# Cross-attention followed by a top-2 mixture-of-experts feed-forward block

A Trainium2 kernel in raw Bass, and a series of changes to it. Each change is traced through the code, then its result is given.

Each engine runs one straight program, and counting semaphores order the engines against each other. The tensor engine transposes keys, queries, probabilities and activations and runs all matmuls into eight PSUM banks that are reused from phase to phase; the scalar and vector engines evacuate them and do normalisation, softmax and routing. Expert weights are split into a high part by the vector engine (`weight_high`) and a low part by GpSimd (`low_parts`), each raising a per-tensor count by one for each expert, and `three_passes` multiplies the high and low parts. The expert loop computes `hidden(n)` chunks and, `LAG` steps later, `project(n)`, with three PSUM banks and four SBUF buffers for the hidden activations. Weighted expert outputs, the last expert's apart, are summed into `acc`, which reuses a slice of `pT`; the sum and the last expert's output are then turned back and added to the residual.

## The inputs

The reference program's inputs, by name, type and shape:

~~~text
x: float32 [2, 256, 128]
ctx_1024: float32 [2, 512, 128]
L0_xattn_scale_factor: float32 [1]
L0_xattn_dropout_p: float32 [1]
L0_ffn_g1: float32 [128]
L0_ffn_be1: float32 [128]
L0_ffn_mix_w: float32 [128, 128]
L0_ffn_mix_b: float32 [128]
L0_ffn_g2: float32 [128]
L0_ffn_be2: float32 [128]
L0_ffn_router_w: float32 [128, 8]
L0_ffn_w1: float32 [8, 128, 512]
L0_ffn_b1: float32 [8, 512]
L0_ffn_w2: float32 [8, 512, 128]
L0_ffn_b2: float32 [8, 128]
~~~

## The kernel

This version passes the check below.

~~~python
from contextlib import ExitStack
import concourse.bass as bass
from concourse import mybir
F32 = mybir.dt.float32
F32R = mybir.dt.float32r
I32 = mybir.dt.int32
ALU = mybir.AluOpType
ACT = mybir.ActivationFunctionType
AX_X = mybir.AxisListType.X
P = 128
EPS = 1e-5
TOP_K = 2
RSQRT_C = 0.9185584209116459
RSQRT_K = 0.27141074355784134 * (1 - 1.9e-7)
RSQRT_A1, RSQRT_A0 = -4.253164463819023, 5.291916161234017
RSQRT_B1, RSQRT_B0 = -0.9063260470190041, 1.713536060778617
def xattn_moe_kernel(nc: bass.Bass, x, ctx_kv, g1, be1, mix_w, mix_b, g2, be2, router_w, w1, b1, w2, b2, out):
    B, S, D = x.shape
    SK = ctx_kv.shape[1]
    E, _, F = w1.shape
    T = B * S // P
    TB = S // P
    KC = SK // P
    FC = F // P
    N = B * S
    Q_STEP = S // KC
    QR = B * KC
    assert D == P and KC == 4 and N == 512 and B == 2
    NCH = E * FC
    H_BANKS = 3
    H_BUFS = 4
    LAG = 3
    ROWS = NCH + 4
    G1, BE1, G2, BE2 = (slice(NCH + i, NCH + i + 1) for i in range(4))
    x_tok = x.rearrange("b (n p) d -> p (b n) d", p=P)
    x_scale_rows = x.rearrange("b (j s) d -> (b j) s d", s=Q_STEP)[:, 0, :]
    out_tok = out.rearrange("b (n p) d -> p (b n) d", p=P)
    kv_tok = ctx_kv.rearrange("b (n p) d -> b p n d", p=P)
    w1_view = w1.rearrange("e d f -> d e f")
    w2_view = w2.rearrange("e (c p) d -> p e c d", p=P)
    weight_rows = nc.dram_tensor("weight_rows", [E, N], F32, kind="Internal").ap()
    with ExitStack() as stack:
        def sb(name, shape, dt=F32):
            return stack.enter_context(nc.sbuf_tensor(name, shape, dt))
        def sem(name):
            return stack.enter_context(nc.semaphore(name))
        bank = [stack.enter_context(nc.psum_tensor(f"bank{i}", [P, 512], F32)) for i in range(8)]
        kT_ps, prep_ps, scale_ps, qT_ps = [bank[3], bank[4]], bank[0], [bank[1], bank[2]], [bank[5], bank[6]]
        score_ps = [bank[7], bank[3], bank[4], bank[5]]
        pT_ps = [(bank[1], bank[2]), (bank[6], bank[7]), (bank[3], bank[1]), (bank[4], bank[5])]
        attn_ps = [bank[2], bank[6], bank[3], bank[4]]
        x1T_ps, mix_ps = [bank[7], bank[1], bank[5], bank[2]], bank[0]
        n2T_ps, logit_ps = [bank[6], bank[3]], bank[4]
        hid_ps, y_ps = [bank[5], bank[7], bank[1]], [bank[0], bank[2]]
        weightT_ps, b2_ps = bank[6], bank[3]
        last_y_ps, accT_ps, last_yT_ps = [bank[2], bank[3]], [bank[4], bank[6]], [bank[0], bank[5]]
        ident = sb("ident", [P, P])
        centering = sb("centering", [P, P])
        row_select = sb("row_select", [QR, QR, P])
        xs = sb("xs", [P, T, D])
        xrows = sb("xrows", [QR, D])
        kv = sb("kv", [P, B, KC, D])
        const_rows = sb("const_rows", [ROWS, P])
        const_cols = sb("const_cols", [P, ROWS])
        mixw = sb("mixw", [P, D])
        mixw1 = sb("mixw1", [P, D])
        mixwg = sb("mixwg", [P, D])
        mixwc = sb("mixwc", [P, D])
        be1_wide = sb("be1_wide", [P, P])
        mixb = sb("mixb", [P, D])
        be1_mixed = sb("be1_mixed", [P, D])
        mix_const = sb("mix_const", [P, D])
        routw = sb("routw", [P, E])
        b2s = sb("b2s", [E, D])
        w1s = sb("w1s", [P, E, F])
        w2s = sb("w2s", [P, E, FC, D])
        w1h = sb("w1h", [P, E, F], F32R)
        w1l = sb("w1l", [P, E, F], F32R)
        w2h = sb("w2h", [P, E, FC, D], F32R)
        w2l = sb("w2l", [P, E, FC, D], F32R)
        stats = sb("stats", [P, T + 1, 6])
        meanvar = sb("meanvar", [P, T + 1, 2])
        var_eps = sb("var_eps", [P, 2 * T])
        guess = sb("guess", [P, 2 * T])
        guess_k = sb("guess_k", [P, 2 * T])
        square = sb("square", [P, 2 * T])
        ratio = sb("ratio", [P, 2 * T])
        quad_a = sb("quad_a", [P, 2 * T])
        quad_b = sb("quad_b", [P, 2 * T])
        rstd0 = sb("rstd0", [P, T + 1])
        rstd1 = sb("rstd1", [P, 2 * T])
        rstd2 = sb("rstd2", [P, T])
        xc = sb("xc", [P, T, D])
        qn = sb("qn", [P, T, D])
        qrows = sb("qrows", [QR, D])
        qT = sb("qT", [P, N])
        kT = sb("kT", [P, B, SK])
        kTs = sb("kTs", [P, B, SK])
        negmax = sb("negmax", [P, T])
        probs = sb("probs", [P, T, SK])
        probsum = sb("probsum", [P, T])
        probrec = sb("probrec", [P, T])
        pT = sb("pT", [P, T, SK])
        x1 = sb("x1", [P, T, D])
        x1T = sb("x1T", [P, T, P])
        x1c = sb("x1c", [P, T, D])
        z = sb("z", [P, T, D])
        zb = sb("zb", [P, T, D])
        x2 = sb("x2", [P, T, D])
        x2c = sb("x2c", [P, T, D])
        u2 = sb("u2", [P, T, D])
        resid = sb("resid", [P, T, D])
        resid_acc = sb("resid_acc", [P, T, D])
        n2T = sb("n2T", [P, N])
        n2h = sb("n2h", [P, N], F32R)
        n2l = sb("n2l", [P, N], F32R)
        negtop = sb("negtop", [P, T])
        lshift = sb("lshift", [P, T, E])
        gate = sb("gate", [P, T, 2 * E])
        gate_rest = sb("gate_rest", [P, T, 2 * E])
        gate_sum = sb("gate_sum", [P, T])
        gate_rec = sb("gate_rec", [P, T])
        top8 = sb("top8", [P, T, 8])
        wanted = sb("wanted", [P, T, 8])
        picked = sb("picked", [P, T, E])
        weight = sb("weight", [P, T, E])
        weightT = sb("weightT", [E, N])
        weight_all = sb("weight_all", [P, E, N])
        hid, y_part, acc = probs, pT[:, 0:2], pT[:, 2]
        hidh = sb("hidh", [P, H_BUFS, N], F32R)
        hidl = sb("hidl", [P, H_BUFS, N], F32R)
        result = sb("result", [P, T, D])
        warm = sb("warm", [P, 1])
        xrows_in, x_in, kv_in = sem("xrows_in"), [sem(f"x_in{b}") for b in range(B)], [sem(f"kv_in{b}") for b in range(B)]
        rows_in, mixw_in, mixb_in, routw_in, b2_in = (sem(n) for n in ("rows_in", "mixw_in", "mixb_in", "routw_in", "b2_in"))
        w1_in = [sem(f"w1_in{e}") for e in range(E)]
        w2_in = [sem(f"w2_in{e}") for e in range(E)]
        pool_step, ident_ready, center_ready, select_ready, mixw1_ready, mix_const_ready, warm_set = (
            sem(n) for n in ("pool_step", "ident_ready", "center_ready", "select_ready", "mixw1_ready", "mix_const_ready", "warm_set"))
        const_tp, const_ready, mixwg_ready, be1_ready, prep_mm, mixwc_ready, be1_mixed_ready = (
            sem(n) for n in ("const_tp", "const_ready", "mixwg_ready", "be1_ready", "prep_mm", "mixwc_ready", "be1_mixed_ready"))
        dve_step = sem("dve_step")
        kT_tp, kT_ready, rstd0_ready, xc_ready, qrows_ready, scale_mm, kTs_ready, qn_dve, qn_act, qT_tp, qT_ready = (
            sem(n) for n in ("kT_tp", "kT_ready", "rstd0_ready", "xc_ready", "qrows_ready", "scale_mm", "kTs_ready", "qn_dve",
                             "qn_act", "qT_tp", "qT_ready"))
        score_ready, negmax_ready, prob_ready, pT_tp, pT_act, pT_dve, attn_ready, x1_ready = (
            sem(n) for n in ("score_ready", "negmax_ready", "prob_ready", "pT_tp", "pT_act", "pT_dve", "attn_ready", "x1_ready"))
        x1T_tp, x1T_ready, mix_ready, x1c_ready, rstd1_ready, z_ready, zb_ready, zb_dve, x2_ready = (
            sem(n) for n in ("x1T_tp", "x1T_ready", "mix_ready", "x1c_ready", "rstd1_ready", "z_ready", "zb_ready", "zb_dve", "x2_ready"))
        x2c_ready, rstd2_ready, u2_dve, u2_act, u2_tp, n2T_ready, n2h_ready, n2l_ready, resid_ready = (
            sem(n) for n in ("x2c_ready", "rstd2_ready", "u2_dve", "u2_act", "u2_tp", "n2T_ready", "n2h_ready", "n2l_ready", "resid_ready"))
        logit_ready, lshift_ready, gate_ready, pads_ready, weight_ready, weightT_tp, weightT_ready = (
            sem(n) for n in ("logit_ready", "lshift_ready", "gate_ready", "pads_ready", "weight_ready", "weightT_tp", "weightT_ready"))
        weights_out, spread_in, b2_ready = sem("weights_out"), [sem(f"spread_in{e}") for e in range(E)], sem("b2_ready")
        w1h_ready, w2h_ready, w1l_ready, w2l_ready = (sem(n) for n in ("w1h_ready", "w2h_ready", "w1l_ready", "w2l_ready"))
        hid_mm, hid_ready, hidh_ready, hidl_ready, hid_used, y_part_ready, acc_ready = (
            sem(n) for n in ("hid_mm", "hid_ready", "hidh_ready", "hidl_ready", "hid_used", "y_part_ready", "acc_ready"))
        last_y_ready, last_part_ready, acc_tp, resid_acc_ready, last_yT_tp, result_ready, out_done = (
            sem(n) for n in ("last_y_ready", "last_part_ready", "acc_tp", "resid_acc_ready", "last_yT_tp", "result_ready", "out_done"))
        block = stack.enter_context(nc.Block())
        def tok(b):
            return slice(b * S, (b + 1) * S)
        def flat(tile, b):
            return tile[:, b * TB:(b + 1) * TB].rearrange("p t d -> p (t d)")
        @block.sync
        def _(sp):
            sp.dma_start(xrows[:], x_scale_rows).then_inc(xrows_in, 16)
            for b in range(B):
                sp.dma_start(xs[:, b * TB:(b + 1) * TB], x_tok[:, b * TB:(b + 1) * TB]).then_inc(x_in[b], 16)
            for b in range(B):
                sp.dma_start(kv[:, b], kv_tok[b]).then_inc(kv_in[b], 16)
            sp.dma_start(const_rows[0:NCH, :], b1.rearrange("e (c p) -> (e c) p", p=P)).then_inc(rows_in, 16)
            for i, v in enumerate((g1, be1, g2, be2)):
                sp.dma_start(const_rows[NCH + i:NCH + i + 1, :], v.rearrange("(o d) -> o d", o=1)).then_inc(rows_in, 16)
            sp.dma_start(mixw[:], mix_w).then_inc(mixw_in, 16)
            for e in range(E):
                sp.dma_start(w1s[:, e], w1_view[:, e]).then_inc(w1_in[e], 16)
                sp.dma_start(w2s[:, e], w2_view[:, e]).then_inc(w2_in[e], 16)
                if e == 0:
                    sp.dma_start(mixb[:], mix_b.partition_broadcast(P)).then_inc(mixb_in, 16)
                    sp.dma_start(routw[:], router_w).then_inc(routw_in, 16)
                    sp.dma_start(b2s[:], b2).then_inc(b2_in, 16)
            sp.wait_ge(weightT_ready, 1)
            sp.dma_start(weight_rows, weightT[:]).then_inc(weights_out, 16)
            sp.wait_ge(weights_out, 16)
            for e in range(E):
                sp.dma_start(weight_all[:, e, :], weight_rows[e, :].partition_broadcast(P)).then_inc(spread_in[e], 16)
            for half in range(2):
                sp.wait_ge(result_ready, half + 1)
                sp.dma_start(out_tok[:, half * TB:(half + 1) * TB], result[:, half * TB:(half + 1) * TB]).then_inc(out_done, 16)
            sp.wait_ge(out_done, 32)
        @block.gpsimd
        def _(pool):
            nc.gpsimd.memset(ident[:], 0.0).then_inc(pool_step, 1)
            pool.wait_ge(pool_step, 1)
            nc.gpsimd.affine_select(out=ident[:], in_=ident[:], compare_op=ALU.not_equal, fill=1.0, base=0,
                                    pattern=[[-1, P]], channel_multiplier=1).then_inc(ident_ready, 1)
            nc.gpsimd.memset(row_select[:], 0.0).then_inc(pool_step, 1)
            pool.wait_ge(pool_step, 2)
            nc.gpsimd.affine_select(out=row_select[:], in_=row_select[:], compare_op=ALU.not_equal, fill=1.0, base=0,
                                    pattern=[[-1, QR], [0, P]], channel_multiplier=1).then_inc(select_ready, 1)
            pool.wait_ge(ident_ready, 1)
            nc.gpsimd.tensor_scalar(centering[:], ident[:], -1.0 / D, None, ALU.add).then_inc(center_ready, 1)
            pool.wait_ge(mixw_in, 16)
            nc.gpsimd.tensor_tensor(mixw1[:], mixw[:], ident[:], ALU.add).then_inc(mixw1_ready, 1)
            def low_parts(e):
                pool.wait_ge(w1h_ready, e + 1)
                nc.gpsimd.tensor_tensor(w1l[:, e], w1s[:, e], w1h[:, e].bitcast(F32), ALU.subtract).then_inc(w1l_ready, 1)
                pool.wait_ge(w2h_ready, e + 1)
                nc.gpsimd.tensor_tensor(w2l[:, e], w2s[:, e], w2h[:, e].bitcast(F32), ALU.subtract).then_inc(w2l_ready, 1)
            low_parts(0)
            pool.wait_ge(mixb_in, 16)
            pool.wait_ge(be1_mixed_ready, 1)
            nc.gpsimd.tensor_tensor(mix_const[:], be1_mixed[:], mixb[:], ALU.add).then_inc(mix_const_ready, 1)
            low_parts(1)
            pool.wait_ge(mix_const_ready, 1)
            for i in range(TB, T):
                pool.wait_ge(z_ready, i - TB + 1)
                nc.gpsimd.tensor_tensor(zb[:, i], z[:, i], mix_const[:], ALU.add).then_inc(zb_ready, 1)
            for i in range(T):
                pool.wait_ge(x2_ready, i + 1)
                nc.gpsimd.tensor_tensor(resid[:, i], x1[:, i], x2[:, i], ALU.add).then_inc(resid_ready, 1)
            for e in range(E - 2):
                if e + 2 < E:
                    low_parts(e + 2)
                if e:
                    pool.wait_ge(y_part_ready, e + 1)
                    pool.wait_ge(acc_ready, e)
                    nc.gpsimd.tensor_tensor(acc, acc, y_part[:, e % 2], ALU.add).then_inc(acc_ready, 1)
        @block.scalar
        def _(act):
            act.wait_ge(warm_set, 1)
            nc.scalar.activation(warm[:], warm[:], ACT.Exp)
            def keys_turned(b):
                act.wait_ge(kT_tp, b + 1)
                nc.scalar.copy(kT[:, b], kT_ps[b][:]).then_inc(kT_ready, 1)
            keys_turned(0)
            act.wait_ge(rstd0_ready, 1)
            act.wait_ge(xc_ready, T)
            for i in range(TB, T):
                nc.scalar.activation(qn[:, i], xc[:, i], ACT.Copy, scale=rstd0[:, i:i + 1]).then_inc(qn_act, 1)
            for b in range(B):
                act.wait_ge(qT_tp, b + 1)
                nc.scalar.copy(qT[:, tok(b)], qT_ps[b][:, 0:S]).then_inc(qT_ready, 1)
                if b == 0:
                    keys_turned(1)
            act.wait_ge(const_tp, 1)
            nc.scalar.copy(const_cols[:], prep_ps[:, 0:ROWS]).then_inc(const_ready, 1)
            act.wait_ge(const_ready, 1)
            act.wait_ge(mixw1_ready, 1)
            nc.scalar.activation(mixwg[:], mixw1[:], ACT.Copy, scale=const_cols[:, G1]).then_inc(mixwg_ready, 1)
            nc.scalar.activation(be1_wide[:], ident[:], ACT.Identity, bias=const_cols[:, BE1], scale=0.0).then_inc(be1_ready, 1)
            def softmax(i):
                act.wait_ge(negmax_ready, i + 1)
                nc.scalar.activation(probs[:, i], score_ps[i][:], ACT.Exp, bias=negmax[:, i:i + 1],
                                     accum_out=probsum[:, i:i + 1]).then_inc(prob_ready, 1)
            def half_pT(i):
                act.wait_ge(pT_tp, i + 1)
                nc.scalar.copy(pT[:, i, 0:256], pT_ps[i][0][:, 0:256]).then_inc(pT_act, 1)
            def x1_turned(i):
                act.wait_ge(x1T_tp, i + 1)
                nc.scalar.copy(x1T[:, i], x1T_ps[i][:, 0:P]).then_inc(x1T_ready, 1)
            softmax(0)
            softmax(1)
            half_pT(0)
            act.wait_ge(prep_mm, 1)
            nc.scalar.copy(mixwc[:], prep_ps[:, 0:D]).then_inc(mixwc_ready, 1)
            nc.scalar.copy(be1_mixed[:], prep_ps[:, D:2 * D]).then_inc(be1_mixed_ready, 1)
            softmax(2)
            half_pT(1)
            softmax(3)
            half_pT(2)
            x1_turned(0)
            half_pT(3)
            for i in range(1, T):
                x1_turned(i)
            act.wait_ge(rstd1_ready, 1)
            act.wait_ge(x1c_ready, T)
            for i in range(TB, T):
                nc.scalar.activation(z[:, i], x1c[:, i], ACT.Copy, scale=rstd1[:, T + i:T + i + 1]).then_inc(z_ready, 1)
            act.wait_ge(rstd2_ready, 1)
            act.wait_ge(x2c_ready, T)
            for i in range(TB, T):
                nc.scalar.activation(u2[:, i], x2c[:, i], ACT.Copy, scale=rstd2[:, i:i + 1]).then_inc(u2_act, 1)
            for b in range(B):
                act.wait_ge(u2_tp, b + 1)
                nc.scalar.activation(n2T[:, tok(b)], n2T_ps[b][:, 0:S], ACT.Identity, bias=const_cols[:, BE2],
                                     scale=const_cols[:, G2]).then_inc(n2T_ready, 1)
            act.wait_ge(lshift_ready, 1)
            act.wait_ge(pads_ready, 1)
            nc.scalar.activation(gate[:, :, 0:E], lshift[:], ACT.Exp).then_inc(gate_ready, 1)
            def silu(n):
                act.wait_ge(hid_mm, n + 1)
                if n >= H_BUFS:
                    act.wait_ge(hidl_ready, n - H_BUFS + 1)
                nc.scalar.activation(hid[:, n % H_BUFS], hid_ps[n % H_BANKS][:], ACT.Silu,
                                     bias=const_cols[:, n:n + 1]).then_inc(hid_ready, 1)
            def high_part(n):
                act.wait_ge(hid_ready, n + 1)
                if n >= H_BUFS:
                    act.wait_ge(hid_used, n - H_BUFS + 1)
                nc.scalar.copy(hidh[:, n % H_BUFS], hid[:, n % H_BUFS]).then_inc(hidh_ready, 1)
            for n in range(NCH - 1):
                silu(n)
                if n:
                    high_part(n - 1)
            n = NCH - 1
            buf = n % H_BUFS
            act.wait_ge(hidl_ready, n - H_BUFS + 1)
            for half in range(2):
                act.wait_ge(hid_mm, n + half + 1)
                nc.scalar.activation(hid[:, buf, tok(half)], hid_ps[(n + half) % H_BANKS][:, 0:S], ACT.Silu,
                                     bias=const_cols[:, n:n + 1]).then_inc(hid_ready, 1)
                if half == 0:
                    high_part(n - 1)
                    act.wait_ge(hid_used, n - H_BUFS + 1)
                act.wait_ge(hid_ready, n + half + 1)
                nc.scalar.copy(hidh[:, buf, tok(half)], hid[:, buf, tok(half)]).then_inc(hidh_ready, 1)
        @block.vector
        def _(dve):
            steps = [0]
            def step(ins):
                steps[0] += 1
                ins.then_inc(dve_step, 1)
            def settle():
                dve.wait_ge(dve_step, steps[0])
            def rsqrt(y, done, fillers):
                n = y.shape[1]
                v, g, gk, sq, r = var_eps[:, 0:n], guess[:, 0:n], guess_k[:, 0:n], square[:, 0:n], ratio[:, 0:n]
                qa, qb = quad_a[:, 0:n], quad_b[:, 0:n]
                fillers = list(fillers)
                def fill(count):
                    for _ in range(min(count, len(fillers))):
                        fillers.pop(0)()
                step(nc.vector.tensor_scalar(g.bitcast(I32), v.bitcast(I32), 1, 0x7FFFFFFF, ALU.logical_shift_right,
                                             ALU.bitwise_xor))
                fill(1)
                settle()
                step(nc.vector.scalar_tensor_tensor(out=sq, in0=g, scalar=2.0 ** -66, in1=g, op0=ALU.mult, op1=ALU.mult))
                step(nc.vector.tensor_scalar(gk, g, RSQRT_K * RSQRT_C ** 0.5 * 2.0 ** -65.5, None, ALU.mult))
                fill(1)
                settle()
                step(nc.vector.scalar_tensor_tensor(out=r, in0=sq, scalar=RSQRT_C * 2.0 ** -65, in1=v, op0=ALU.mult,
                                                    op1=ALU.mult))
                fill(1)
                settle()
                step(nc.vector.scalar_tensor_tensor(out=qb, in0=r, scalar=RSQRT_B1, in1=r, op0=ALU.add, op1=ALU.mult))
                step(nc.vector.scalar_tensor_tensor(out=qa, in0=r, scalar=RSQRT_A1, in1=r, op0=ALU.add, op1=ALU.mult))
                fill(1)
                settle()
                step(nc.vector.scalar_tensor_tensor(out=qb, in0=qb, scalar=RSQRT_B0, in1=gk, op0=ALU.add, op1=ALU.mult))
                fill(len(fillers))
                settle()
                nc.vector.scalar_tensor_tensor(out=y, in0=qa, scalar=RSQRT_A0, in1=qb, op0=ALU.add,
                                               op1=ALU.mult).then_inc(done, 1)
                dve.wait_ge(done, 1)
            def centered(dst, src, done):
                return [lambda i=i: nc.vector.tensor_scalar(dst[:, i], src[:, i], meanvar[:, i, 0:1], None,
                                                            ALU.subtract).then_inc(done, 1) for i in range(T)]
            def weight_high(e):
                dve.wait_ge(w1_in[e], 16)
                nc.vector.tensor_copy(w1h[:, e], w1s[:, e]).then_inc(w1h_ready, 1)
                dve.wait_ge(w2_in[e], 16)
                nc.vector.tensor_copy(w2h[:, e], w2s[:, e]).then_inc(w2h_ready, 1)
            nc.vector.memset(warm[:], 0.0).then_inc(warm_set, 1)
            nc.vector.memset(gate[:], -1.0).then_inc(pads_ready, 1)
            step(nc.vector.memset(wanted[:], -1.0))
            step(nc.vector.memset(meanvar[:], 1.0))
            dve.wait_ge(xrows_in, 16)
            step(nc.vector.bn_stats(stats[0:QR, T], xrows[:]))
            for i in range(T):
                dve.wait_ge(x_in[i // TB], 16)
                step(nc.vector.bn_stats(stats[:, i], xs[:, i]))
            settle()
            step(nc.vector.bn_aggr(meanvar[0:QR, T], stats[0:QR, T]))
            for i in range(T):
                step(nc.vector.bn_aggr(meanvar[:, i], stats[:, i]))
            settle()
            step(nc.vector.tensor_scalar(var_eps[:, 0:T + 1], meanvar[:, :, 1], EPS, None, ALU.add))
            settle()
            rsqrt(rstd0[:], rstd0_ready, centered(xc, xs, xc_ready))
            nc.vector.tensor_scalar(qrows[:], xrows[:], meanvar[0:QR, T, 0:1], rstd0[0:QR, T:T + 1], ALU.subtract,
                                    ALU.mult).then_inc(qrows_ready, 1)
            dve.wait_ge(xc_ready, T)
            for i in range(TB):
                nc.vector.tensor_scalar(qn[:, i], xc[:, i], rstd0[:, i:i + 1], None, ALU.mult).then_inc(qn_dve, 1)
            for b in range(B):
                dve.wait_ge(kT_ready, b + 1)
                dve.wait_ge(scale_mm, b + 1)
                nc.vector.tensor_tensor(kTs[:, b], kT[:, b], scale_ps[b][:], ALU.mult).then_inc(kTs_ready, 1)
            weight_high(0)
            def row_max(i):
                dve.wait_ge(score_ready, i + 1)
                nc.vector.reduce_max(negmax[:, i:i + 1], score_ps[i][:], AX_X, negate=True).then_inc(negmax_ready, 1)
            def half_pT(i):
                dve.wait_ge(pT_tp, i + 1)
                nc.vector.tensor_copy(pT[:, i, 256:512], pT_ps[i][1][:, 0:256]).then_inc(pT_dve, 1)
            def recip_sum(i):
                dve.wait_ge(prob_ready, i + 1)
                step(nc.vector.reciprocal(probrec[:, i:i + 1], probsum[:, i:i + 1]))
            def attended(i):
                settle()
                dve.wait_ge(attn_ready, i + 1)
                nc.vector.scalar_tensor_tensor(out=x1[:, i], in0=attn_ps[i][:, 0:D], scalar=probrec[:, i:i + 1],
                                               in1=xs[:, i], op0=ALU.mult, op1=ALU.add).then_inc(x1_ready, 1)
            def x1_stats(i):
                dve.wait_ge(x1_ready, i + 1)
                step(nc.vector.bn_stats(stats[:, i], x1[:, i]))
            row_max(0)
            row_max(1)
            half_pT(0)
            recip_sum(0)
            row_max(2)
            half_pT(1)
            recip_sum(1)
            attended(0)
            row_max(3)
            half_pT(2)
            recip_sum(2)
            attended(1)
            x1_stats(0)
            half_pT(3)
            recip_sum(3)
            x1_stats(1)
            attended(2)
            weight_high(1)
            x1_stats(2)
            attended(3)
            x1_stats(3)
            settle()
            for i in range(T):
                step(nc.vector.bn_aggr(meanvar[:, i], stats[:, i]))
            settle()
            step(nc.vector.tensor_scalar(var_eps[:, 0:T], meanvar[:, 0:T, 1], 1.0 + EPS, EPS * EPS, ALU.mult, ALU.add))
            step(nc.vector.tensor_scalar(var_eps[:, T:2 * T], meanvar[:, 0:T, 1], EPS, None, ALU.add))
            settle()
            rsqrt(rstd1[:], rstd1_ready, centered(x1c, x1, x1c_ready))
            dve.wait_ge(x1c_ready, T)
            dve.wait_ge(mix_const_ready, 1)
            for i in range(TB):
                nc.vector.scalar_tensor_tensor(out=zb[:, i], in0=x1c[:, i], scalar=rstd1[:, T + i:T + i + 1],
                                               in1=mix_const[:], op0=ALU.mult, op1=ALU.add).then_inc(zb_dve, 1)
            dve.wait_ge(mix_ready, T)
            for i in range(T):
                if i < TB:
                    dve.wait_ge(zb_dve, i + 1)
                else:
                    dve.wait_ge(zb_ready, i - TB + 1)
                nc.vector.scalar_tensor_tensor(out=x2[:, i], in0=mix_ps[:, i * D:(i + 1) * D], scalar=rstd1[:, i:i + 1],
                                               in1=zb[:, i], op0=ALU.mult, op1=ALU.add).then_inc(x2_ready, 1)
                if i:
                    dve.wait_ge(x2_ready, i)
                    step(nc.vector.bn_stats(stats[:, i - 1], x2[:, i - 1]))
            dve.wait_ge(x2_ready, T)
            step(nc.vector.bn_stats(stats[:, T - 1], x2[:, T - 1]))
            settle()
            for i in range(T):
                step(nc.vector.bn_aggr(meanvar[:, i], stats[:, i]))
            settle()
            step(nc.vector.tensor_scalar(var_eps[:, 0:T], meanvar[:, 0:T, 1], EPS, None, ALU.add))
            settle()
            rsqrt(rstd2[:], rstd2_ready, centered(x2c, x2, x2c_ready))
            dve.wait_ge(x2c_ready, T)
            for i in range(TB):
                nc.vector.tensor_scalar(u2[:, i], x2c[:, i], rstd2[:, i:i + 1], None, ALU.mult).then_inc(u2_dve, 1)
            for b in range(B):
                dve.wait_ge(n2T_ready, b + 1)
                nc.vector.tensor_copy(n2h[:, tok(b)], n2T[:, tok(b)]).then_inc(n2h_ready, 1)
                dve.wait_ge(n2h_ready, b + 1)
                nc.vector.tensor_tensor(n2l[:, tok(b)], n2T[:, tok(b)], n2h[:, tok(b)].bitcast(F32),
                                        ALU.subtract).then_inc(n2l_ready, 1)
            dve.wait_ge(logit_ready, T)
            logits = logit_ps[:, 0:T * E].rearrange("p (t e) -> p t e", e=E)
            step(nc.vector.reduce_max(negtop[:], logits, AX_X, negate=True))
            settle()
            nc.vector.tensor_tensor(lshift[:], logits, negtop[:].unsqueeze(2).broadcast_to([P, T, E]),
                                    ALU.add).then_inc(lshift_ready, 1)
            weight_high(2)
            def route_sums():
                dve.wait_ge(gate_ready, 1)
                step(nc.vector.reduce_sum(gate_sum[:], gate[:, :, 0:E], AX_X))
                for i in range(T):
                    step(nc.vector.max(top8[:, i], gate[:, i, 0:E]))
                settle()
                step(nc.vector.reciprocal(gate_rec[:], gate_sum[:]))
                step(nc.vector.tensor_copy(wanted[:, :, 0:TOP_K], top8[:, :, 0:TOP_K]))
            def route_pick():
                settle()
                for i in range(T):
                    step(nc.vector.match_replace(gate_rest[:, i], wanted[:, i], gate[:, i], 0.0))
                settle()
                step(nc.vector.tensor_tensor(picked[:], gate[:, :, 0:E], gate_rest[:, :, 0:E], ALU.subtract))
            def route_weights():
                settle()
                nc.vector.tensor_tensor(weight[:], picked[:], gate_rec[:].unsqueeze(2).broadcast_to([P, T, E]),
                                        ALU.mult).then_inc(weight_ready, 1)
            def route_turned():
                dve.wait_ge(weightT_tp, 1)
                nc.vector.tensor_copy(weightT[:], weightT_ps[0:E, :]).then_inc(weightT_ready, 1)
            def low_part(n):
                dve.wait_ge(hidh_ready, n + 1)
                if n >= H_BUFS:
                    dve.wait_ge(hid_used, n - H_BUFS + 1)
                nc.vector.tensor_tensor(hidl[:, n % H_BUFS], hid[:, n % H_BUFS], hidh[:, n % H_BUFS].bitcast(F32),
                                        ALU.subtract).then_inc(hidl_ready, 1)
            def weigh(e):
                dve.wait_ge(hid_used, (e + 1) * FC)
                dve.wait_ge(spread_in[e], 16)
                if e >= 3:
                    dve.wait_ge(acc_ready, e - 1)
                nc.vector.tensor_tensor(y_part[:, e % 2], y_ps[e % 2][:], weight_all[:, e], ALU.mult).then_inc(y_part_ready, 1)
                if e == 0:
                    dve.wait_ge(b2_ready, 1)
                    dve.wait_ge(y_part_ready, 1)
                    nc.vector.tensor_tensor(acc, b2_ps[:], y_part[:, 0], ALU.add).then_inc(acc_ready, 1)
                if e == E - 2:
                    dve.wait_ge(acc_ready, e)
                    dve.wait_ge(y_part_ready, e + 1)
                    nc.vector.tensor_tensor(acc, acc, y_part[:, e % 2], ALU.add).then_inc(acc_ready, 1)
            for n in range(NCH - 1):
                low_part(n)
                if n < 4:
                    (route_sums, route_pick, route_weights, route_turned)[n]()
                if n % FC == 1 and n // FC + 3 < E:
                    weight_high(n // FC + 3)
                if n >= 2 * FC and n % FC == 0:
                    weigh(n // FC - 2)
            weigh(E - 2)
            n = NCH - 1
            buf = n % H_BUFS
            dve.wait_ge(hid_used, n - H_BUFS + 1)
            for half in range(2):
                dve.wait_ge(hidh_ready, n + half + 1)
                nc.vector.tensor_tensor(hidl[:, buf, tok(half)], hid[:, buf, tok(half)], hidh[:, buf, tok(half)].bitcast(F32),
                                        ALU.subtract).then_inc(hidl_ready, 1)
            dve.wait_ge(resid_ready, T)
            dve.wait_ge(acc_tp, 1)
            for half in range(2):
                nc.vector.tensor_tensor(flat(resid_acc, half), accT_ps[half][:, 0:S], flat(resid, half),
                                        ALU.add).then_inc(resid_acc_ready, 1)
            dve.wait_ge(spread_in[E - 1], 16)
            for half in range(2):
                dve.wait_ge(last_y_ready, half + 1)
                nc.vector.tensor_tensor(y_part[:, (E - 1) % 2, tok(half)], last_y_ps[half][:, 0:S],
                                        weight_all[:, E - 1, tok(half)], ALU.mult).then_inc(last_part_ready, 1)
            for half in range(2):
                dve.wait_ge(resid_acc_ready, half + 1)
                dve.wait_ge(last_yT_tp, half + 1)
                nc.vector.tensor_tensor(flat(result, half), last_yT_ps[half][:, 0:S], flat(resid_acc, half),
                                        ALU.add).then_inc(result_ready, 1)
        @block.tensor
        def _(pe):
            def turn(dst, n, src):
                return nc.tensor.transpose(dst[:, n * P:(n + 1) * P], src, ident[:])
            pe.wait_ge(ident_ready, 1)
            for b in range(B):
                pe.wait_ge(kv_in[b], 16)
                for j in range(KC):
                    last = turn(kT_ps[b], j, kv[:, b, j])
                last.then_inc(kT_tp, 1)
            pe.wait_ge(qrows_ready, 1)
            pe.wait_ge(select_ready, 1)
            for b in range(B):
                for j in range(KC):
                    last = nc.tensor.matmul(scale_ps[b][:, j * P:(j + 1) * P], row_select[:, b * KC + j], qrows[:],
                                            start=True, stop=True)
                last.then_inc(scale_mm, 1)
                for k in range(TB):
                    if b == 0:
                        pe.wait_ge(qn_dve, k + 1)
                    else:
                        pe.wait_ge(qn_act, k + 1)
                    last = turn(qT_ps[b], k, qn[:, b * TB + k])
                last.then_inc(qT_tp, 1)
            pe.wait_ge(rows_in, 80)
            nc.tensor.transpose(prep_ps[:, 0:ROWS], const_rows[:], ident[0:ROWS, 0:ROWS]).then_inc(const_tp, 1)
            def scores(i):
                pe.wait_ge(qT_ready, i // TB + 1)
                pe.wait_ge(kTs_ready, i // TB + 1)
                if i == 1:
                    pe.wait_ge(kT_ready, B)
                nc.tensor.matmul(score_ps[i][:], qT[:, i * P:(i + 1) * P], kTs[:, i // TB], start=True,
                                 stop=True).then_inc(score_ready, 1)
            def prepare_mix():
                pe.wait_ge(mixwg_ready, 1)
                pe.wait_ge(be1_ready, 1)
                pe.wait_ge(center_ready, 1)
                nc.tensor.matmul(prep_ps[:, 0:D], centering[:], mixwg[:], start=True, stop=True)
                nc.tensor.matmul(prep_ps[:, D:2 * D], be1_wide[:], mixw1[:], start=True, stop=True).then_inc(prep_mm, 1)
            def turn_probs(i):
                pe.wait_ge(prob_ready, i + 1)
                if i == 0:
                    pe.wait_ge(kTs_ready, B)
                if i == 2:
                    pe.wait_ge(pT_act, 1)
                for j in range(KC):
                    last = turn(pT_ps[i][j // 2], j % 2, probs[:, i, j * P:(j + 1) * P])
                last.then_inc(pT_tp, 1)
            def attend(i):
                pe.wait_ge(pT_act, i + 1)
                pe.wait_ge(pT_dve, i + 1)
                for j in range(KC):
                    last = nc.tensor.matmul(attn_ps[i][:, 0:D], pT[:, i, j * P:(j + 1) * P], kv[:, i // TB, j],
                                            start=(j == 0), stop=(j == KC - 1))
                last.then_inc(attn_ready, 1)
            def turn_x1(i):
                pe.wait_ge(x1_ready, i + 1)
                turn(x1T_ps[i], 0, x1[:, i]).then_inc(x1T_tp, 1)
            def mix(i):
                pe.wait_ge(x1T_ready, i + 1)
                if i == 0:
                    pe.wait_ge(mixwc_ready, 1)
                    pe.wait_ge(be1_mixed_ready, 1)
                nc.tensor.matmul(mix_ps[:, i * D:(i + 1) * D], x1T[:, i], mixwc[:], start=True,
                                 stop=True).then_inc(mix_ready, 1)
            scores(0)
            scores(1)
            prepare_mix()
            scores(2)
            turn_probs(0)
            scores(3)
            turn_probs(1)
            attend(0)
            turn_probs(2)
            attend(1)
            turn_x1(0)
            turn_probs(3)
            attend(2)
            turn_x1(1)
            mix(0)
            attend(3)
            turn_x1(2)
            mix(1)
            turn_x1(3)
            mix(2)
            mix(3)
            for b in range(B):
                for k in range(TB):
                    if b == 0:
                        pe.wait_ge(u2_dve, k + 1)
                    else:
                        pe.wait_ge(u2_act, k + 1)
                    last = turn(n2T_ps[b], k, u2[:, b * TB + k])
                last.then_inc(u2_tp, 1)
            pe.wait_ge(routw_in, 16)
            for i in range(T):
                pe.wait_ge(n2T_ready, i // TB + 1)
                nc.tensor.matmul(logit_ps[:, i * E:(i + 1) * E], n2T[:, i * P:(i + 1) * P], routw[:], start=True,
                                 stop=True).then_inc(logit_ready, 1)
            def three_passes(ps, high, low, moving_high, moving_low, start, stop):
                nc.tensor.matmul(ps, high, moving_high, start=start, stop=False)
                nc.tensor.matmul(ps, low, moving_high, start=False, stop=False)
                return nc.tensor.matmul(ps, high, moving_low, start=False, stop=stop)
            def hidden(n):
                e, w = n // FC, slice((n % FC) * P, (n % FC + 1) * P)
                if n == 0:
                    pe.wait_ge(n2l_ready, B)
                if n >= H_BANKS:
                    pe.wait_ge(hid_ready, n - H_BANKS + 1)
                if n % FC == 0:
                    pe.wait_ge(w1l_ready, e + 1)
                if n < NCH - 1:
                    three_passes(hid_ps[n % H_BANKS][:], w1h[:, e, w], w1l[:, e, w], n2h[:], n2l[:], True,
                                 True).then_inc(hid_mm, 1)
                    return
                for half in range(2):
                    pe.wait_ge(hid_ready, n + half - H_BANKS + 1)
                    three_passes(hid_ps[(n + half) % H_BANKS][:, 0:S], w1h[:, e, w], w1l[:, e, w], n2h[:, tok(half)],
                                 n2l[:, tok(half)], True, True).then_inc(hid_mm, 1)
            def project(n):
                e, c, buf = n // FC, n % FC, n % H_BUFS
                if c == 0:
                    pe.wait_ge(w2l_ready, e + 1)
                    if e >= 2:
                        pe.wait_ge(y_part_ready, e - 1)
                pe.wait_ge(hidl_ready, n + 1)
                if e < E - 1:
                    three_passes(y_ps[e % 2][:], w2h[:, e, c], w2l[:, e, c], hidh[:, buf], hidl[:, buf], c == 0,
                                 c == FC - 1).then_inc(hid_used, 1)
                    return
                for half in range(2):
                    if c == FC - 1:
                        pe.wait_ge(hidl_ready, n + half + 1)
                    last = three_passes(last_y_ps[half][:, 0:S], w2h[:, e, c], w2l[:, e, c], hidh[:, buf, tok(half)],
                                        hidl[:, buf, tok(half)], c == 0, c == FC - 1)
                    if c == FC - 1:
                        last.then_inc(last_y_ready, 1)
                if c < FC - 1:
                    last.then_inc(hid_used, 1)
            def turn_weights():
                pe.wait_ge(weight_ready, 1)
                for i in range(T):
                    last = nc.tensor.transpose(weightT_ps[0:E, i * P:(i + 1) * P], weight[:, i], ident[:])
                last.then_inc(weightT_tp, 1)
            def weighted_b2():
                pe.wait_ge(weightT_ready, 1)
                pe.wait_ge(b2_in, 16)
                nc.tensor.matmul(b2_ps[:], b2s[:], weightT[:], start=True, stop=True).then_inc(b2_ready, 1)
            for n in range(NCH + LAG - 1):
                if n < NCH:
                    hidden(n)
                if n >= LAG:
                    project(n - LAG)
                if n == LAG:
                    turn_weights()
                if n == LAG + 1:
                    weighted_b2()
            pe.wait_ge(acc_ready, E - 1)
            for i in range(T):
                last = turn(accT_ps[i // TB], i % TB, acc[:, i * P:(i + 1) * P])
            last.then_inc(acc_tp, 1)
            project(NCH - 1)
            for half in range(2):
                pe.wait_ge(last_part_ready, half + 1)
                for k in range(TB):
                    i = half * TB + k
                    last = turn(last_yT_ps[half], k, y_part[:, (E - 1) % 2, i * P:(i + 1) * P])
                last.then_inc(last_yT_tp, 1)
_INS = ['x', 'ctx_1024', 'L0_ffn_g1', 'L0_ffn_be1', 'L0_ffn_mix_w', 'L0_ffn_mix_b', 'L0_ffn_g2', 'L0_ffn_be2',
        'L0_ffn_router_w', 'L0_ffn_w1', 'L0_ffn_b1', 'L0_ffn_w2', 'L0_ffn_b2']
_OUT = ((2, 256, 128), 'float32')
def kernel(**inputs):
    import numpy as _np
    import concourse.bacc as _bacc
    from concourse import mybir as _mybir
    from concourse.bass_utils import run_bass_kernel_spmd as _run
    nc = _bacc.Bacc("TRN2", target_bir_lowering=False, num_devices=1)
    arrays, args = {}, []
    for name in _INS:
        a = _np.ascontiguousarray(inputs[name])
        arrays[f"in_{name}_dram"] = a
        args.append(nc.dram_tensor(f"in_{name}_dram", a.shape, _mybir.dt.from_np(a.dtype), kind="ExternalInput").ap())
    args.append(nc.dram_tensor("out_dram", _OUT[0], _mybir.dt.from_np(_np.dtype(_OUT[1])), kind="ExternalOutput").ap())
    xattn_moe_kernel(nc, *args)
    r = _run(nc, [arrays], core_ids=[0])
    return r.results[0]["out_dram"]
~~~

## The check

Each version is built for the chip and then run in the instruction-level simulator with its race detector on. The run must end, and the outputs must be finite and agree with the reference within bounds. A version can fail by a data race (a PSUM bank conflict among them), a semaphore race, a deadlock, NaN or inf, wrong values, a read of memory that it has not written, or a refusal by the build. The simulator fills memory that was never written with NaN and refuses most reads of bytes that still belong to an earlier tile.

## Change 1, to the kernel above

~~~diff
--- before.py
+++ after.py
@@ -3,6 +3,7 @@
 from concourse import mybir
 F32 = mybir.dt.float32
 F32R = mybir.dt.float32r
+BF16 = mybir.dt.bfloat16
 I32 = mybir.dt.int32
 ALU = mybir.AluOpType
 ACT = mybir.ActivationFunctionType
@@ -220,9 +221,10 @@
             for i in range(T):
                 pool.wait_ge(x2_ready, i + 1)
                 nc.gpsimd.tensor_tensor(resid[:, i], x1[:, i], x2[:, i], ALU.add).then_inc(resid_ready, 1)
+            low_parts(3)
             for e in range(E - 2):
-                if e + 2 < E:
-                    low_parts(e + 2)
+                if e + 4 < E:
+                    low_parts(e + 4)
                 if e:
                     pool.wait_ge(y_part_ready, e + 1)
                     pool.wait_ge(acc_ready, e)
~~~

The change defines `BF16`, adds `low_parts(3)` after the `resid` loop on GpSimd, and makes the following loop call `low_parts(e + 4)` instead of `low_parts(e + 2)`. Two things are to be checked: whether `w1l[:, 2]` and `w2l[:, 2]` are written before `hidden` and `project` read them, and whether `w1l_ready` and `w2l_ready` reaching `e + 1` means expert `e`'s slices are complete.

GpSimd's calls are now `low_parts(0)`, `low_parts(1)`, `low_parts(3)`, and `low_parts(e + 4)` with arguments from 4 upward. `low_parts` holds the subtractions that fill `w1l` and `w2l`, so slice 2 of each stays unwritten. `low_parts(3)` does proceed: it waits for `w1h_ready` at 4, and the fourth call, `weight_high(3)` at `n` = 1, needs no hidden chunks but expert 0's.

The third count of `w1l_ready` therefore comes from filling `w1l[:, 3]`. `hidden(n)` at `n` = `2 * FC` has `e` = 2 and executes `pe.wait_ge(w1l_ready, e + 1)`, a wait for 3, which that count meets. The second matmul of `three_passes` then takes `w1l[:, e, w]` with `e` = 2 as its `low` operand and reads memory that was never written. A count of `e + 1` has stopped standing for expert `e`.

The tensor engine reaches this point because experts 0 and 1 have their slices. `project(2 * FC)` would read `w2l[:, 2]` under the same wrong count, but it is issued `LAG` = 3 loop steps later, so `w1l` is met first.

Verdict: it reads memory that it has not written, or goes out of bounds.

Result: the version read memory that it had not written, or went out of bounds.

~~~text
RuntimeError: Attempt to read data for sbuf tensor w1l (id: 27) accessed memory that's uninitialized
~~~

## Change 2, to the kernel above

~~~diff
--- before.py
+++ after.py
@@ -3,6 +3,7 @@
 from concourse import mybir
 F32 = mybir.dt.float32
 F32R = mybir.dt.float32r
+BF16 = mybir.dt.bfloat16
 I32 = mybir.dt.int32
 ALU = mybir.AluOpType
 ACT = mybir.ActivationFunctionType
@@ -30,6 +31,8 @@
     H_BANKS = 3
     H_BUFS = 4
     LAG = 3
+    WARM_START = 10
+    WARM_NORMS = 26
     ROWS = NCH + 4
     G1, BE1, G2, BE2 = (slice(NCH + i, NCH + i + 1) for i in range(4))
     x_tok = x.rearrange("b (n p) d -> p (b n) d", p=P)
@@ -54,6 +57,7 @@
         hid_ps, y_ps = [bank[5], bank[7], bank[1]], [bank[0], bank[2]]
         weightT_ps, b2_ps = bank[6], bank[3]
         last_y_ps, accT_ps, last_yT_ps = [bank[2], bank[3]], [bank[4], bank[6]], [bank[0], bank[5]]
+        warm_ps = bank[7]
         ident = sb("ident", [P, P])
         centering = sb("centering", [P, P])
         row_select = sb("row_select", [QR, QR, P])
@@ -107,8 +111,7 @@
         z = sb("z", [P, T, D])
         zb = sb("zb", [P, T, D])
         x2 = sb("x2", [P, T, D])
-        x2c = sb("x2c", [P, T, D])
-        u2 = sb("u2", [P, T, D])
+        x2c, u2 = xc, qn
         resid = sb("resid", [P, T, D])
         resid_acc = sb("resid_acc", [P, T, D])
         n2T = sb("n2T", [P, N])
@@ -131,6 +134,7 @@
         hidl = sb("hidl", [P, H_BUFS, N], F32R)
         result = sb("result", [P, T, D])
         warm = sb("warm", [P, 1])
+        zeros = sb("zeros", [P, 512], BF16)
         xrows_in, x_in, kv_in = sem("xrows_in"), [sem(f"x_in{b}") for b in range(B)], [sem(f"kv_in{b}") for b in range(B)]
         rows_in, mixw_in, mixb_in, routw_in, b2_in = (sem(n) for n in ("rows_in", "mixw_in", "mixb_in", "routw_in", "b2_in"))
         w1_in = [sem(f"w1_in{e}") for e in range(E)]
@@ -139,7 +143,7 @@
             sem(n) for n in ("pool_step", "ident_ready", "center_ready", "select_ready", "mixw1_ready", "mix_const_ready", "warm_set"))
         const_tp, const_ready, mixwg_ready, be1_ready, prep_mm, mixwc_ready, be1_mixed_ready = (
             sem(n) for n in ("const_tp", "const_ready", "mixwg_ready", "be1_ready", "prep_mm", "mixwc_ready", "be1_mixed_ready"))
-        dve_step = sem("dve_step")
+        dve_step, zeros_ready = sem("dve_step"), sem("zeros_ready")
         kT_tp, kT_ready, rstd0_ready, xc_ready, qrows_ready, scale_mm, kTs_ready, qn_dve, qn_act, qT_tp, qT_ready = (
             sem(n) for n in ("kT_tp", "kT_ready", "rstd0_ready", "xc_ready", "qrows_ready", "scale_mm", "kTs_ready", "qn_dve",
                              "qn_act", "qT_tp", "qT_ready"))
@@ -213,6 +217,7 @@
             pool.wait_ge(be1_mixed_ready, 1)
             nc.gpsimd.tensor_tensor(mix_const[:], be1_mixed[:], mixb[:], ALU.add).then_inc(mix_const_ready, 1)
             low_parts(1)
+            low_parts(2)
             pool.wait_ge(mix_const_ready, 1)
             for i in range(TB, T):
                 pool.wait_ge(z_ready, i - TB + 1)
@@ -220,9 +225,10 @@
             for i in range(T):
                 pool.wait_ge(x2_ready, i + 1)
                 nc.gpsimd.tensor_tensor(resid[:, i], x1[:, i], x2[:, i], ALU.add).then_inc(resid_ready, 1)
+            low_parts(3)
             for e in range(E - 2):
-                if e + 2 < E:
-                    low_parts(e + 2)
+                if e + 4 < E:
+                    low_parts(e + 4)
                 if e:
                     pool.wait_ge(y_part_ready, e + 1)
                     pool.wait_ge(acc_ready, e)
@@ -362,6 +368,7 @@
                 nc.vector.tensor_copy(w1h[:, e], w1s[:, e]).then_inc(w1h_ready, 1)
                 dve.wait_ge(w2_in[e], 16)
                 nc.vector.tensor_copy(w2h[:, e], w2s[:, e]).then_inc(w2h_ready, 1)
+            nc.vector.memset(zeros[:], 0.0).then_inc(zeros_ready, 1)
             nc.vector.memset(warm[:], 0.0).then_inc(warm_set, 1)
             nc.vector.memset(gate[:], -1.0).then_inc(pads_ready, 1)
             step(nc.vector.memset(wanted[:], -1.0))
@@ -408,6 +415,8 @@
                 step(nc.vector.bn_stats(stats[:, i], x1[:, i]))
             row_max(0)
             row_max(1)
+            weight_high(1)
+            weight_high(2)
             half_pT(0)
             recip_sum(0)
             row_max(2)
@@ -423,7 +432,6 @@
             recip_sum(3)
             x1_stats(1)
             attended(2)
-            weight_high(1)
             x1_stats(2)
             attended(3)
             x1_stats(3)
@@ -475,7 +483,7 @@
             settle()
             nc.vector.tensor_tensor(lshift[:], logits, negtop[:].unsqueeze(2).broadcast_to([P, T, E]),
                                     ALU.add).then_inc(lshift_ready, 1)
-            weight_high(2)
+            weight_high(3)
             def route_sums():
                 dve.wait_ge(gate_ready, 1)
                 step(nc.vector.reduce_sum(gate_sum[:], gate[:, :, 0:E], AX_X))
@@ -517,12 +525,13 @@
                     dve.wait_ge(acc_ready, e)
                     dve.wait_ge(y_part_ready, e + 1)
                     nc.vector.tensor_tensor(acc, acc, y_part[:, e % 2], ALU.add).then_inc(acc_ready, 1)
+            routing = {0: route_sums, 1: route_pick, 2: route_weights, 5: route_turned}
             for n in range(NCH - 1):
                 low_part(n)
-                if n < 4:
-                    (route_sums, route_pick, route_weights, route_turned)[n]()
-                if n % FC == 1 and n // FC + 3 < E:
-                    weight_high(n // FC + 3)
+                if n in routing:
+                    routing[n]()
+                if n % FC == 1 and n // FC + 4 < E:
+                    weight_high(n // FC + 4)
                 if n >= 2 * FC and n % FC == 0:
                     weigh(n // FC - 2)
             weigh(E - 2)
@@ -550,8 +559,13 @@
                                         ALU.add).then_inc(result_ready, 1)
         @block.tensor
         def _(pe):
+            def keep_warm(products):
+                for _ in range(products):
+                    nc.tensor.matmul(warm_ps[:], zeros[:, 0:P], zeros[:], start=True, stop=True)
             def turn(dst, n, src):
                 return nc.tensor.transpose(dst[:, n * P:(n + 1) * P], src, ident[:])
+            pe.wait_ge(zeros_ready, 1)
+            keep_warm(WARM_START)
             pe.wait_ge(ident_ready, 1)
             for b in range(B):
                 pe.wait_ge(kv_in[b], 16)
@@ -634,6 +648,7 @@
             turn_x1(3)
             mix(2)
             mix(3)
+            keep_warm(WARM_NORMS)
             for b in range(B):
                 for k in range(TB):
                     if b == 0:
@@ -701,9 +716,9 @@
                     hidden(n)
                 if n >= LAG:
                     project(n - LAG)
-                if n == LAG:
+                if n == LAG + 2:
                     turn_weights()
-                if n == LAG + 1:
+                if n == LAG + 3:
                     weighted_b2()
             pe.wait_ge(acc_ready, E - 1)
             for i in range(T):
~~~

The change adds `keep_warm` matmuls, splits expert weights earlier, delays the routing transposes, and lets `x2c` and `u2` share the storage of `xc` and `qn`. Two things are to be checked: whether every reader of `xc` and `qn` has finished before `x2c` and `u2` overwrite them, and whether `keep_warm` writes `bank[7]` only when no other value there is still to be read.

`xc` is read by the vector engine's scalings into `qn[:, 0:2]` and the scalar engine's into `qn[:, 2:4]`. `qn` is read by the transposes into `qT_ps`, which wait for `qn_dve` and `qn_act` and end with `qT_tp` at 2. The scalar engine waits for that before raising `qT_ready` to 2; `scores(2)` waits for this 2, and `row_max(2)` waits for `score_ready` at 3. The vector engine's `x2c` and `u2` writes stand after `row_max(2)`, and the scalar engine's `u2` writes stand after its own `qT_tp` wait, so every old read has finished.

The 10 start-up matmuls precede `scores(0)`, the first other writer of `bank[7]`. Before the 26, its last value is `x1T_ps[0]`; `mix(0)` waits for `x1T_ready` from the copy that reads it, and stands ahead of `keep_warm(WARM_NORMS)`. `hidden(1)` later overwrites the bank with `start` true.

`weight_high` and `low_parts` still run in expert order, and the third `w1h_ready` count precedes the `zb_ready` wait. `route_turned` at 5 waits for `turn_weights`, issued at `LAG + 2` = 5; the `low_part(5)` ahead of it needs `hidden(6)`, which is issued before `weighted_b2` waits at `LAG + 3` = 6.

Verdict: it passes the check.

Result: the version passed the check.

## Change 3, to the kernel above

~~~diff
--- before.py
+++ after.py
@@ -213,6 +213,7 @@
             pool.wait_ge(be1_mixed_ready, 1)
             nc.gpsimd.tensor_tensor(mix_const[:], be1_mixed[:], mixb[:], ALU.add).then_inc(mix_const_ready, 1)
             low_parts(1)
+            low_parts(2)
             pool.wait_ge(mix_const_ready, 1)
             for i in range(TB, T):
                 pool.wait_ge(z_ready, i - TB + 1)
~~~

The change adds a `low_parts(2)` call on GpSimd after `low_parts(1)` and before the `zb` adds, leaving the later loop as it was. Two things are to be checked: whether `w1h_ready` and `w2h_ready` can reach 3 before the vector engine needs `zb_ready`, and whether `w1l_ready` and `w2l_ready` reaching `e + 1` still means expert `e`'s slices are complete.

The added `low_parts(2)` opens with a wait for `w1h_ready` at 3. The vector engine gives count 1 in `weight_high(0)` and count 2 in `weight_high(1)` after `attended(2)`; count 3 comes from `weight_high(2)`, which follows `lshift`. Ahead of `lshift` in the same program stands the `x2` loop, whose step `i` = 2 executes `dve.wait_ge(zb_ready, i - TB + 1)`, a wait for 1 with `TB` = 2.

`zb_ready` is raised by GpSimd's `zb` adds, which now stand behind `low_parts(2)`. GpSimd holds with `w1h_ready` at 2 of 3, the vector engine holds with `zb_ready` at 0 of 1, and each missing count lies behind the other's wait. The scalar engine stops at `rstd2_ready` and the tensor engine at `u2_dve`, so the circle is closed.

At the second place, the later loop calls `low_parts(2)` again at `e` = 0. The fourth count of `w1l_ready` would then stand for expert 2, while `hidden(3 * FC)` takes it for expert 3. That fault lies past the `zb` adds, so the deadlock is met first.

Verdict: it deadlocks.

Result: the version deadlocked.

~~~text
DeadlockException: Deadlock detected!
simulate(): machine quiescent with 27 timeline(s) still parked — deadlock:
  core 0 I-126: parked on SemWait { wait: SyncWait { sync_type: semaphore, id: 195, ant_name: Some("w1h_ready"), wait_mode: sem_ge_imm, wait_value: Some(3), wait_reg: None }, receive_overhead_ns: 35 }
  core 0 I-128: parked on DeviceAcquire { device: Engine { engine: Pool, component: WAIT_STAGE }, role: OTHER, parts: DeviceParts { mask: 65535, mode: 0 } }
  core 0 I-130: parked on DeviceAcquire { device: Engine { engine: Pool, component: WAIT_STAGE }, role: OTHER, parts: DeviceParts { mask: 65535, mode: 0 } }
  core 0 I-235: parked on SemWait { wait: SyncWait { sync_type: semaphore, id: 170, ant_name: Some("rstd2_ready"), wait_mode: sem_ge_imm, wait_value: Some(1), wait_reg: None }, receive_overhead_ns: 4 }
[cut]
~~~

## Change 4, on top of change 2

~~~diff
--- before.py
+++ after.py
@@ -432,6 +432,7 @@
             recip_sum(3)
             x1_stats(1)
             attended(2)
+            weight_high(1)
             x1_stats(2)
             attended(3)
             x1_stats(3)
@@ -483,7 +484,7 @@
             settle()
             nc.vector.tensor_tensor(lshift[:], logits, negtop[:].unsqueeze(2).broadcast_to([P, T, E]),
                                     ALU.add).then_inc(lshift_ready, 1)
-            weight_high(3)
+            weight_high(2)
             def route_sums():
                 dve.wait_ge(gate_ready, 1)
                 step(nc.vector.reduce_sum(gate_sum[:], gate[:, :, 0:E], AX_X))
~~~

The change adds a `weight_high(1)` call after `attended(2)` and makes the call after `lshift` `weight_high(2)` instead of `weight_high(3)`. Two things are to be checked: whether the added writes to `w1h` and `w2h` are ordered against the reads in `low_parts(1)` and `low_parts(2)`, and whether `w1h[:, 3]` and `w2h[:, 3]` are written before `low_parts(3)`, `hidden` and `project` read them.

`weight_high(1)` now runs after `row_max(1)` and again after `attended(2)`. The second run rewrites `w1h[:, 1]` behind `w1_in[1]`, already met. `low_parts(1)` reads `w1h[:, 1]` once `w1h_ready` is 2, the first run's count. Between the runs the vector engine waits on load semaphores and on `pT_tp`, `prob_ready`, `score_ready`, `attn_ready`, `x1_ready` and `dve_step`. These come from the loads and from the tensor, scalar and vector engines, none of which has by then waited on a count that GpSimd raises in or after `low_parts(1)`; `w1l_ready` is first awaited in `hidden(0)`, much later. The rewrite is thus unordered against GpSimd's read, a data race. The repeated `weight_high(2)` is ordered, since the `zb_ready` wait precedes it and the `zb` adds follow `low_parts(2)`. The recopied bytes are equal, so this race alone would not change the values read.

At the second place the calls are 0, 1, 2, 1, 2, then `n // FC + 4` from 4, so `w1h[:, 3]` is left unwritten while `w1h_ready` still reaches 4. `low_parts(3)` would read it, a real fault. It stands behind the `x2_ready` waits, and `x2` is computed after the repeated `weight_high(1)`, so the race is met first.

Verdict: it fails with a data race.

Result: the version failed with a data race.

~~~text
RaceCondition: Single-core race (core 0)
WRITE(w1h) without proper synchronization with prior op READ(w1h) which is Pool instruction #15, but this WRITE is only synchronized with Pool instructions through #11.
Prior Instruction I-122 :  PL TensorTensor wait:S[w1h_ready]>=2 out=[dt.float32r@w1l_set+512:[[4096, 128], [1, 512]]] in=[dt.float32@w1s_set+512:[[4096, 128], [1, 512]], dt.float32@w1h_set+512:[[4096, 128], [1, 512]]] op=AluOpType.subtract  update:S[w1l_ready]++1
Current Instruction I-533 : DVE TensorCopy wait:S[w1_in1]>=16 out=[dt.float32r@w1h_set+512:[[4096, 128], [1, 512]]] in=[dt.float32@w1s_set+512:[[4096, 128], [1, 512]]]  update:S[w1h_ready]++1
~~~
